# A change to a kernel

A Trainium2 kernel in Tile for eight cores. Each change is traced through the code before it is run; then its result is given, and at the end why.

## The inputs

From the reference program:

~~~python
kernel_name = 'mk_adaln_d1_jaxref_r4_ea2fef'
~~~

The reference program's inputs, by name, type and shape, before any split over the cores:

~~~text
L0_attn_x: bfloat16 [8, 512, 256]
L0_attn_ln_gamma: bfloat16 [256]
L0_attn_ln_beta: bfloat16 [256]
L0_attn_W_in: bfloat16 [1024, 256]
L0_attn_conv_w: bfloat16 [512, 1, 4]
L0_attn_conv_b: bfloat16 [512]
L0_attn_W_out: bfloat16 [256, 512]
L0_attn_A: bfloat16 [16, 16]
L0_attn_Bm: bfloat16 [16, 512]
L0_attn_Cm: bfloat16 [16, 512]
L0_ffn_w1: bfloat16 [8, 256, 1024]
L0_ffn_b1: bfloat16 [8, 1024]
L0_ffn_w2: bfloat16 [8, 1024, 256]
L0_ffn_b2: bfloat16 [8, 256]
L0_ffn_wr: bfloat16 [256, 8]
L0_ffn_br: bfloat16 [8]
L0_c: bfloat16 [8, 256]
L0_wmod: bfloat16 [256, 1536]
~~~

## The kernel

This version passes the check below. Parts that the changes do not touch are left out, as marked.

~~~python
import concourse.bass as bass
import concourse.tile as tile
from concourse import mybir
from concourse.libnrt import PhysicalAddress, get_dma_mask_from_physical, logical_to_physical_core_id
from concourse.kernels.custom_comms.operand import DstId, remote_transfer
BF = mybir.dt.bfloat16
FH = mybir.dt.float16
F32 = mybir.dt.float32
I32 = mybir.dt.int32
U32 = mybir.dt.uint32
ET = mybir.EngineType
OP = mybir.AluOpType
AF = mybir.ActivationFunctionType
AX = mybir.AxisListType
EPS = 1e-5
KEEP = set("""b1 erow slr x2 xh fin ident identh onesH iota_h pcol gsb mT c1T gT gb2 vals slot P gate ds4 b1T pcol_i vec ot_0 ot_1""".split()) | {
    f"w{m}_{e}" for m in (1, 2) for e in range(8)}
BLK = (0, 1, 4, 5)
CORES = ("core_a", "core_b", "hbm")
def input_shard_spec():
    return {
        "L0_attn_x": (CORES, None, None),
        "L0_c": (CORES, None),
    }
def kernel(tc, ins, outs):
# ... lines 26 to 30 left out
    with ExitStack() as ctx:
        cp = ctx.enter_context(tc.tile_pool(name="cp", bufs=1))
        every = cp.tile([128, 4, 8, 256], BF, name="every")
        actx = ExitStack()
        cur = {"p": cp}
        def T(name, shape, dt=F32):
            return (cp if name in KEEP else cur["p"]).tile(shape, dt, name=name)
        cur["p"] = actx.enter_context(tc.tile_pool(name="ap", bufs=1))
        wp = actx.enter_context(tc.tile_pool(name="wp", bufs=2))
# ... lines 40 to 45 left out
        wmod = T("wmod", [128, 2, 1536], BF)
# ... lines 47 to 53 left out
        nc.sync.dma_start(out=bm[:], in_=ins["L0_attn_Bm"][:, :])
        nc.sync.dma_start(out=wmod[:, :, 512:1536], in_=wmod_v[:, :, 512:1536])
        wout = T("wout", [128, 2, 512], BF)
        nc.sync.dma_start(out=wout[:], in_=wout_d[:, :].rearrange("(k p) i -> p k i", p=128))
        a_nat = T("a_nat", [16, 16], BF)
        convw = T("convw", [128, 4, 4], BF)
# ... lines 60 to 62 left out
        nc.sync.dma_start(out=vrow[0:16, :], in_=ins["L0_ffn_b2"][:, :].rearrange("e (k d) -> (e k) d", k=2))
        wr = T("wr", [128, 2, 8], BF)
        nc.sync.dma_start(out=wr[:], in_=ins["L0_ffn_wr"][:, :].rearrange("(k p) e -> p k e", p=128))
        cm = T("cm", [128, 512], BF)
        convb_h = T("convb_h", [128, 4], BF)
# ... lines 68 to 73 left out
        man = ctx.enter_context(tc.manual_schedule(engines={ET.PE, ET.DVE, ET.Activation, ET.Pool}))
        onesb = T("onesb", [128, 128], BF)
        nc.vector.memset(onesb[:], 1.0)
        onesf = T("onesf", [128, 128])
        nc.vector.memset(onesf[:], 1.0)
# ... lines 79 to 81 left out
        nc.scalar.activation(warm[:], onesf[0:1, 0:8], AF.Silu)
        ident = T("ident", [128, 128], BF)
        nc.gpsimd.affine_select(out=ident[:], in_=onesb[:], pattern=[[-1, 128]], compare_op=OP.is_equal,
                                fill=0.0, base=0, channel_multiplier=1)
        nc.gpsimd.dma_start(out=a_nat[:], in_=ins["L0_attn_A"][:, :])
        nc.gpsimd.dma_start(out=convw[:], in_=ins["L0_attn_conv_w"][:, :, :].rearrange("(p q) o k -> p q (o k)", p=128))
        sel = T("sel", [128, 128], BF)
        nc.gpsimd.affine_select(out=sel[:], in_=onesb[:], pattern=[[1, 128]], compare_op=OP.is_equal,
                                fill=0.0, base=-112, channel_multiplier=-1)
        pw_all = T("pw", [128, 9, 32])
# ... lines 92 to 101 left out
        mrow_b, m8row_b = T("mrow_b", [128, 144], BF), T("m8row_b", [128, 128], BF)
        br = T("br", [128, 8], BF)
        m64row_b = T("m64row_b", [128, 112], BF)
        for t_ in (pw_all[:], br[:], cm[:], mrow[:], m8row[:], m64row[:]):
            nc.vector.memset(t_, 0.0)
        for r_ in (mrow, m8row, m64row):
            nc.vector.tensor_copy(r_[0:16, 0:16], ident[0:16, 0:16])
        nc.gpsimd.dma_start(out=cm[0:16, :], in_=ins["L0_attn_Cm"][:, :])
        nc.gpsimd.dma_start(out=br[0:1, :], in_=ins["L0_ffn_br"][:].rearrange("(o e) -> o e", o=1))
        for t_ in (btl[:], state[:], hcar[:], mrow_b[:], m8row_b[:], m64row_b[:], xp[:, :, 0:3], c3[:], zbt[:, :, 0:112], z2[:, 0:112]):
            nc.vector.memset(t_, 0.0)
# ... lines 113 to 120 left out
        def rstd_of(var, name, between=()):
            between = list(between)
            def gap():
                if between:
                    between.pop(0)()
            n = var.shape[-1]
            ve, yi, t, r = T(name + "v", [128, n]), T(name + "i", [128, n], I32), T(name + "t", [128, n]), T(name, [128, n])
            nc.vector.tensor_scalar_add(ve[:], var, EPS)
# ... lines 129 to 134 left out
            nc.vector.scalar_tensor_tensor(out=t[:], in0=t[:], scalar=0.6122585141758884, in1=ve[:], op0=OP.mult, op1=OP.mult)
            gap()
            nc.vector.scalar_tensor_tensor(out=t[:], in0=t[:], scalar=-2.0429872213244833, in1=t[:], op0=OP.add, op1=OP.mult)
            gap()
            nc.vector.scalar_tensor_tensor(out=r[:], in0=t[:], scalar=1.8759771596373278, in1=y, op0=OP.add, op1=OP.mult)
            while between:
                gap()
            return r
        def stats(dst, src):
            st = wp.tile([128, 6], F32, name="bnst", bufs=4)
            nc.vector.bn_stats(out=st[:], in_=src)
            return lambda: nc.vector.bn_aggr(out=dst, in_=st[:])
        def gatefix(out, g, name):
            sg, ab = T(name + "s", list(g.shape)), T(name + "a", list(g.shape))
            nc.vector.tensor_scalar(out=sg[:], in0=g, scalar1=0.0, scalar2=2.0, op0=OP.is_ge, op1=OP.mult)
            nc.vector.scalar_tensor_tensor(out=ab[:], in0=g, scalar=-1.0, in1=g, op0=OP.mult, op1=OP.max)
            nc.vector.tensor_scalar_max(ab[:], ab[:], 0.25)
            nc.vector.scalar_tensor_tensor(out=out, in0=sg[:], scalar=-1.0, in1=ab[:], op0=OP.add, op1=OP.mult)
        with tc.tile_pool(name="pa", bufs=1, space=bass.MemoryType.PSUM) as pa:
            def MM():
                return pa.tile([128, 512], F32, name="mm", bufs=8)
            def TR():
                return MM()[:].bitcast(BF)[:, 0:512]
            def SM():
                return MM()[:, 0:128]
            wps = MM()
            def spin(n, after=None):
                if after is not None:
                    nc.tensor.matmul(wps[0:4, 0:4], after, after, start=True, stop=True)
                for _ in range(n):
                    nc.tensor.matmul(wps[:], ident[:], ident[:].unsqueeze(1).broadcast_to([128, 4, 128]), start=True, stop=True)
            S = T("S", [128, 2, 128], BF)
            Sf = T("Sf", [128, 2])
            Sc = T("Sc", [128, 2, 2], BF)
            def power(k):
                ps = SM()
                nc.tensor.matmul(ps[0:16, 0:16], pw[k - 1][:, 16:32], pw[k - 1][:, 0:16], start=True, stop=True)
                nc.tensor.matmul(ps[0:16, 16:32], pw[k - 1][:, 0:16], pw[k - 1][:, 16:32], start=True, stop=True)
                nc.scalar.copy(pw[k][0:16, :], ps[0:16, 0:32])
            def modmm(o, c0, w, start=True):
                for k in range(2):
                    nc.tensor.matmul(o, S[:, k, :], wmod[:, k, c0:c0 + w], start=(start and k == 0), stop=(k == 1))
            def row(r, k, have, take):
                ps = SM()
                nc.tensor.matmul(ps[0:16, 0:take * 16], pw[k][:, 0:16], r[:, 0:take * 16], start=True, stop=True)
                return lambda: nc.scalar.copy(r[0:16, have * 16:(have + take) * 16], ps[0:16, 0:take * 16])
            winT = T("winT", [128, 2, 8, 128], BF)
            def wint(hh, k):
                ps = TR()
                for q in range(4):
                    nc.tensor.transpose(ps[:, q * 128:(q + 1) * 128], win[:, hh * 4 + q, k * 128:(k + 1) * 128], ident[:])
                return lambda: nc.scalar.copy(winT[:, k, hh * 4:hh * 4 + 4, :].rearrange("p q n -> p (q n)"), ps[:])
            xT = T("xT", [128, 2, 512], BF)
            def xtr(k):
                ps = TR()
                for j in range(4):
                    nc.tensor.transpose(ps[:, j * 128:(j + 1) * 128], x[:, j, k * 128:(k + 1) * 128], ident[:])
                return lambda: nc.scalar.copy(xT[:, k, :], ps[:])
            mv1, mv2, mv3 = T("mv1", [128, 4, 2]), T("mv2", [128, 4, 2]), T("mv3", [128, 4, 2])
            sa, ca1, ga = modbc[:, 0, :], modbc[:, 1, :], modbc[:, 2, :]
            diag = T("diag", [128, 4, 128], BF)
            convwf = T("convwf", [128, 16])
            def mkdiag(lo, hi):
                for i in range(lo, hi):
                    nc.gpsimd.tensor_scalar(out=diag[:, i, :], in0=ident[:], scalar1=convwf[:, i:i + 1], scalar2=None, op0=OP.mult)
            spin(3)
            psca, pssa = MM(), MM()
            psc_ = MM()
            for k in range(2):
                nc.tensor.matmul(psc_[:, k * 128:(k + 1) * 128], c_row[0:1, k * 128:(k + 1) * 128], onesb[0:1, 0:128],
                                 start=True, stop=True)
            psA = TR()
            nc.tensor.transpose(psA[0:16, 0:16], a_nat[:], ident[0:16, 0:16])
            nc.tensor.matmul(psca[:, 0:256], o128[:], onesb[:].unsqueeze(1).broadcast_to([128, 2, 128]), start=True, stop=False)
            nc.scalar.activation(S[:], psc_[:, 0:256].rearrange("p (k n) -> p k n", k=2), AF.Silu)
            nc.scalar.copy(pw[0][0:16, 0:16], a_nat[:])
            nc.scalar.copy(pw[0][0:16, 16:32], psA[0:16, 0:16])
            nc.scalar.activation(Sf[:], psc_[:, 0:256:128], AF.Silu)
            nc.gpsimd.tensor_copy(Sc[:, :, 0], Sf[:])
            nc.gpsimd.tensor_sub(Sc[:, :, 1], Sf[:], Sc[:, :, 0])
            nc.gpsimd.tensor_copy(convwf[:], convw[:].rearrange("p q k -> p (q k)"))
            mkdiag(0, 4)
            spin(1)
            modmm(psca[:, 0:256], 256, 256, start=False)
            power(1)
            nc.scalar.copy(ca1, psca[:, 0:256])
# ... lines 221 to 231 left out
            def vmul(j):
                nc.vector.scalar_tensor_tensor(out=v[:, j, :], in0=x[:, j, :], scalar=mv1[:, j, 0:1], in1=ca1,
                                               op0=OP.subtract, op1=OP.mult)
            def hadd(j):
                nc.vector.scalar_tensor_tensor(out=h[:, j, :], in0=v[:, j, :], scalar=rs1[:, j:j + 1], in1=sa,
                                               op0=OP.mult, op1=OP.add)
            idle = lambda: None
            rs1 = rstd_of(mv1[:, :, 1], "rs1", [idle, idle, lambda: vmul(0), idle, lambda: vmul(1)])
            nc.vector.scalar_tensor_tensor(out=nb1[:], in0=mv1[:, :, 0], scalar=-1.0, in1=rs1[:], op0=OP.mult, op1=OP.mult)
# ... lines 241 to 253 left out
            w00 = wint(0, 0)
            spin(1)
            power(5)
            r3 = row(mrow, 3, 8, 1)
# ... lines 258 to 263 left out
            hadd(1)
            ag0 = stats(mv2[:, 0, :], h[:, 0, :])
            hadd(2)
            ag1 = stats(mv2[:, 1, :], h[:, 1, :])
            ag2 = stats(mv2[:, 2, :], h[:, 2, :])
            ag0()
            ag1()
            ag3 = stats(mv2[:, 3, :], h[:, 3, :])
            ag2()
            ag3()
            rs2 = rstd_of(mv2[:, :, 1], "rs2")
            nb2 = T("nb2", [128, 4])
            nc.vector.scalar_tensor_tensor(out=nb2[:, 3:4], in0=mv2[:, 3, 0:1], scalar=-1.0, in1=rs2[:, 3:4], op0=OP.mult, op1=OP.mult)
            hn = T("hn", [128, 4, 256], BF)
            for j in range(3):
                nc.vector.tensor_scalar(out=hn[:, j, :], in0=h[:, j, :], scalar1=mv2[:, j, 0:1], scalar2=rs2[:, j:j + 1],
                                        op0=OP.subtract, op1=OP.mult)
            w01 = wint(0, 1)
            spin(1)
            power(6)
            r8b = row(m8row, 5, 4, 4)
            nc.scalar.copy(m64row[0:16, 16:32], pw[6][0:16, 16:32])
            r8b()
            w01()
            w10 = wint(1, 0)
            spin(1)
            power(7)
            w10()
            w11 = wint(1, 1)
            psv = TR()
            nc.tensor.transpose(psv[:, 0:20], vrow[0:20, :], ident[0:20, 0:20])
            bmT = T("bmT", [128, 4, 16], BF)
            psb = TR()
            for q in range(4):
                nc.tensor.transpose(psb[:, q * 16:(q + 1) * 16], bm[:, q:512:4], ident[0:16, 0:16])
            power(8)
            nc.scalar.copy(vec[:], psv[:, 0:20])
            nc.scalar.copy(bmT[:].rearrange("p q s -> p (q s)"), psb[:, 0:64])
            psg = MM()
            modmm(psg[:, 0:256], 512, 256)
            nc.scalar.activation(hn[:, 3, :], h[:, 3, :], AF.Identity, bias=nb2[:, 3:4], scale=rs2[:, 3:4])
            psb2 = MM()
            for q in range(4):
                nc.tensor.matmul(psb2[0:16, 0:256], bmT[:, q, :], win[:, q, :], start=(q == 0), stop=(q == 3))
# ... lines 308 to 310 left out
            for k in (1, 0):
                for j in range(4):
                    nc.tensor.transpose(psx[k][:, j * 128:(j + 1) * 128], hn[:, j, k * 128:(k + 1) * 128], ident[:])
            gaf = T("gaf", [128, 256])
            nc.vector.tensor_scalar(out=xnT[:, 0, :], in0=psx[0][:], scalar1=gam[:, 0:1], scalar2=bet[:, 0:1], op0=OP.mult, op1=OP.add)
# ... lines 316 to 318 left out
            for k in range(2):
                ps = SM()
                nc.tensor.matmul(ps[:, 0:128], btl[:, k * 128:(k + 1) * 128], mrow[:, 0:128], start=True, stop=True)
                zc.append(ps)
            ra()
            for k in range(2):
                nc.scalar.copy(zbt[:, k, 112:240], zc[k][:, 0:128])
            gatefix(gaf[:], ga, "gfr")
            def xproj(q):
                ps = MM()
                for k in range(2):
                    nc.tensor.matmul(ps[:], winT[:, k, q, :], xnT[:, k, :], start=(k == 0), stop=(k == 1))
                nc.scalar.copy(xp[:, q, 3:515], ps[:])
# ... lines 332 to 334 left out
            def zproj(q):
                psz = MM()
                for k in range(2):
                    nc.tensor.matmul(psz[:], winT[:, k, 4 + q, :], xnT[:, k, :], start=(k == 0), stop=(k == 1))
                nc.scalar.activation(tz[:, q, :], psz[:], AF.Tanh, scale=0.5)
            def conv(q):
                psc = MM()
                for tap in range(4):
                    nc.tensor.matmul(psc[:], diag[:, q * 4 + tap, :], xp[:, q, tap:tap + 512], start=(tap == 0), stop=(tap == 3))
                nc.scalar.activation(xc[:, q, :], psc[:], AF.Silu, bias=convb[:, q:q + 1])
            def dconv(q):
                tp = [wp.tile([128, 512], BF, name=f"tp{i}", bufs=2) for i in range(4)]
                def taps():
                    for tap in range(4):
                        nc.vector.tensor_scalar(out=tp[tap][:], in0=xp[:, q, tap:tap + 512],
                                                scalar1=convwf[:, q * 4 + tap:q * 4 + tap + 1], scalar2=None, op0=OP.mult)
                def sums():
                    nc.vector.tensor_add(tp[0][:], tp[0][:], tp[1][:])
                    nc.vector.tensor_add(tp[2][:], tp[2][:], tp[3][:])
                    nc.vector.tensor_add(tp[0][:], tp[0][:], tp[2][:])
                return taps, sums, lambda: nc.scalar.activation(xc[:, q, :], tp[0][:], AF.Silu, bias=convb[:, q:q + 1])
            nc.gpsimd.tensor_copy(mrow_b[0:16, :], mrow[0:16, :])
            nc.gpsimd.tensor_copy(m8row_b[0:16, :], m8row[0:16, :])
# ... lines 358 to 373 left out
            s1 = T("s1", [128, 64], BF)
            ps = SM()
            n = 0
            for i in range(8):
# ... lines 378 to 380 left out
                    n += 1
            nc.scalar.copy(s1[:], ps[:, 0:64])
            ps2 = SM()
            nc.tensor.matmul(ps2[:, 0:128], sel[:], m8row_b[:], start=True, stop=True)
            nc.scalar.copy(z2[:, 112:240], ps2[:, 0:128])
            w11()
            xproj(2)
            z3 = T("z3", [128, 112], BF)
            ps3 = SM()
            nc.tensor.matmul(ps3[:, 0:112], sel[:], m64row_b[:], start=True, stop=True)
            nc.scalar.copy(z3[:], ps3[:, 0:112])
            s2 = T("s2", [128, 8], BF)
            ps = SM()
            for i in range(8):
                nc.tensor.matmul(ps[:, 0:8], z2[:, (7 - i) * 16:(7 - i) * 16 + 128], s1[:, i:64:8], start=(i == 0), stop=(i == 7))
            nc.scalar.copy(s2[:], ps[:, 0:8])
            a1()
            c1_()
            psT = SM()
            for c in range(12):
                for k in range(2):
                    nc.tensor.matmul(psT[:, c * 2:c * 2 + 2], wmod[:, k, c * 128:(c + 1) * 128], Sc[:, k, :], start=(k == 0), stop=(k == 1))
            ps = SM()
            for k in range(7):
                nc.tensor.matmul(ps[0:16, k + 1:8], z3[:, k * 16:(k + 1) * 16], s2[:, 0:7 - k], start=(k == 0), stop=(k == 6),
                                 skip_group_check=True)
            nc.scalar.copy(c3[0:16, 1:8], ps[0:16, 1:8])
            t3()
            mT = T("mT", [128, 12])
            nc.vector.reduce_sum(mT[:], psT[:, 0:24].rearrange("p (c v) -> p c v", v=2), axis=AX.X)
            saT, sbT = mT[:, 0:2], mT[:, 6:8]
            zproj(1)
            ps = SM()
            for jc in range(1, 8):
                nc.tensor.matmul(ps[0:16, jc * 8:(jc + 1) * 8], ident[:, (jc - 1) * 16:jc * 16], s2[:], start=(jc == 1), stop=False,
                                 skip_group_check=True)
            for jc in range(8):
                nc.tensor.matmul(ps[0:16, jc * 8:(jc + 1) * 8], m8row_b[:, jc * 16:(jc + 1) * 16], c3[:], start=False, stop=True,
                                 skip_group_check=True)
            nc.scalar.copy(hcar[0:16].rearrange("p c j -> p j c"), ps[0:16, 0:64].rearrange("p (j c) -> p j c", j=8))
            c1T = T("c1T", [128, 2, 2])
            nc.vector.tensor_scalar_add(c1T[:], mT[:].rearrange("p (a b k) -> p a b k", a=2, b=3)[:, :, 1, :], 1.0)
            ca1T, cb1T = c1T[:, 0, :], c1T[:, 1, :]
            gT = T("gT", [128, 2, 2])
            gatefix(gT[:], mT[:].rearrange("p (a b k) -> p a b k", a=2, b=3)[:, :, 2, :], "gfc")
            gaT, gbT = gT[:, 0, :], gT[:, 1, :]
            a3()
            zproj(3)
            c3_()
            dg = T("dg", [128, 2, 128], BF)
            for k in range(2):
                nc.gpsimd.tensor_scalar(out=dg[:, k, :], in0=ident[:], scalar1=gaT[:, k:k + 1], scalar2=0.5, op0=OP.mult, op1=OP.mult)
            def bc8(v):
                return v.unsqueeze(2).broadcast_to([128, 2, 8])
            C = T("C", [128, 2, 32])
            wg, wg2 = T("wg", [128, 2, 8]), T("wg2", [128, 2, 8])
            rA, rG = T("rA", [128, 2, 2, 32], BF), T("rG", [128, 2, 2, 8], BF)
            kc = T("kc", [128, 4, 8])
            nc.gpsimd.tensor_tensor(out=C[:, :, 0:8], in0=wr[:], in1=bc8(cb1T), op=OP.mult)
            nc.gpsimd.tensor_tensor(out=C[:, :, 24:32], in0=wr[:], in1=bc8(sbT), op=OP.mult)
            nc.gpsimd.tensor_tensor(out=wg[:], in0=C[:, :, 0:8], in1=bc8(gaT), op=OP.mult)
            nc.gpsimd.tensor_tensor(out=C[:, :, 8:16], in0=wg[:], in1=bc8(ca1T), op=OP.mult)
            nc.gpsimd.tensor_tensor(out=C[:, :, 16:24], in0=wg[:], in1=bc8(saT), op=OP.mult)
            nc.gpsimd.tensor_scalar(out=wg2[:], in0=wg[:], scalar1=0.5, scalar2=None, op0=OP.mult)
            nc.gpsimd.tensor_copy(rA[:, :, 0, :], C[:])
            nc.gpsimd.tensor_copy(rG[:, :, 0, :], wg2[:])
            nc.gpsimd.tensor_sub(rA[:, :, 1, :], C[:], rA[:, :, 0, :])
            nc.gpsimd.tensor_sub(rG[:, :, 1, :], wg2[:], rG[:, :, 0, :])
            t2()
            ps = MM()
            for j in range(8):
                nc.tensor.matmul(ps[0:16, j * 64:(j + 1) * 64], ident[:, j * 16:(j + 1) * 16], s1[:], start=(j == 0), stop=False,
                                 skip_group_check=True)
            for j in range(8):
                nc.tensor.matmul(ps[0:16, j * 64:(j + 1) * 64], mrow_b[:, (j + 1) * 16:(j + 2) * 16],
                                 hcar[:].rearrange("p c j -> p (c j)"), start=False, stop=True, skip_group_check=True)
            nc.scalar.copy(state[0:16].rearrange("p n j -> p j n"), ps[0:16, :].rearrange("p (j n) -> p j n", j=8))
            state_f = state[:].rearrange("p n j -> p (n j)")
            a2()
            conv(0)
            zproj(0)
            c2_()
            def gate(q):
                psy = MM()
                nc.tensor.matmul(psy[:], ident[:], xc[:, q, :], start=True, stop=False)
                nc.tensor.matmul(psy[:], cm[:, q:512:4], state_f, start=False, stop=True)
                nc.vector.scalar_tensor_tensor(out=yT[:, q, :], in0=tz[:, q, :], scalar=1.0, in1=psy[:], op0=OP.add, op1=OP.mult)
            woutT = T("woutT", [128, 4, 256], BF)
            def woutt(k):
                ps = MM()
                for q in range(4):
                    nc.tensor.matmul(ps[:, q * 128:(q + 1) * 128], wout[:, k, q:512:4], dg[:, k, :], start=True, stop=True)
                return lambda: nc.scalar.copy(woutT[:, :, k * 128:(k + 1) * 128], ps[:].rearrange("p (q n) -> p q n", q=4))
            gate(1)
            gate(3)
            zproj(2)
            wt0 = woutt(0)
            wt0()
            wt1 = woutt(1)
            wt1()
            nc.scalar.activation(warm[:], onesf[0:1, 0:8], AF.Gelu)
            gate(0)
            psk = SM()
            for v_ in range(2):
                for k in range(2):
                    nc.tensor.matmul(psk[:, 0:32], onesb[:], rA[:, k, v_, :], start=(k == 0 and v_ == 0), stop=False, skip_group_check=True)
            nc.tensor.matmul(psk[:, 24:32], onesb[:], br[:], start=False, stop=True, skip_group_check=True)
            psw = SM()
            for q in range(4):
                for k in range(2):
                    nc.tensor.matmul(psw[:, q * 16:(q + 1) * 16], wout[:, k, q:512:4], rG[:, k].rearrange("p v e -> p (v e)"),
                                     start=(k == 0), stop=(k == 1))
            gate(2)
            ww, wwb = T("ww", [128, 4, 8]), T("wwb", [128, 4, 2, 8], BF)
            XW = T("XW", [128, 4, 16])
            nc.vector.reduce_sum(ww[:], psw[:, 0:64].rearrange("p (q v e) -> p q e v", q=4, v=2), axis=AX.X)
            nc.scalar.copy(kc[:].rearrange("p a e -> p (a e)"), psk[:, 0:32])
            csum, csp, cst, lb = [kc[:, i, :].unsqueeze(1).broadcast_to([128, 4, 8]) for i in range(4)]
            iota_h = T("iota_h", [128, 512], FH)
            iota_i = T("iota_i", [128, 512], I32)
            pcol_i = T("pcol_i", [128, 4], I32)
            nc.gpsimd.iota(iota_i[:], pattern=[[1, 512]], base=0, channel_multiplier=0)
            nc.gpsimd.iota(pcol_i[:], pattern=[[128, 4]], base=0, channel_multiplier=1)
            before = T("before", [128, 128], BF)
            nc.gpsimd.affine_select(out=before[:], in_=onesb[:], pattern=[[1, 128]], compare_op=OP.is_gt,
                                    fill=0.0, base=0, channel_multiplier=-1)
            iota8 = T("iota8", [128, 8])
            pcol = T("pcol", [128, 4])
            identh = T("identh", [128, 128], FH)
            onesH = T("onesH", [128, 128], FH)
            nc.gpsimd.tensor_copy(iota8[:], iota_i[:, 0:8])
            nc.gpsimd.tensor_copy(iota_h[:], iota_i[:])
            nc.gpsimd.tensor_copy(pcol[:], pcol_i[:])
            nc.gpsimd.tensor_copy(onesH[:], onesb[:])
            nc.gpsimd.tensor_copy(identh[:], ident[:])
            gb2 = T("gb2", [128, 8, 2])
            for dt_ in range(2):
                nc.gpsimd.tensor_scalar(out=gb2[:, :, dt_], in0=vec[:, dt_:16:2], scalar1=gbT[:, dt_:dt_ + 1], scalar2=None, op0=OP.mult)
            nc.gpsimd.memset(b1[:], 0.0)
            nc.gpsimd.dma_start(out=b1[0:8, :], in_=ins["L0_ffn_b1"][:, :])
            gsb = T("gsb", [128, 2, 1024], BF)
            nc.gpsimd.memset(gsb[:, :, 512:1024], 0.0)
            ots = [T(f"ot_{i}", [128, 2, 512], BF) for i in range(2)]
            for o in ots:
                nc.gpsimd.memset(o[:], 0.0)
            erow = T("erow", [128, 8, 512], BF)
            nc.gpsimd.tensor_copy(erow[:], ident[:, 0:8].unsqueeze(2).broadcast_to([128, 8, 512]))
            def tok(v):
                return v.unsqueeze(2).broadcast_to([128, 4, 8])
            px = [MM(), MM()]
            psl = SM()
            pxj = [px[j // 2][:, (j % 2) * 256:(j % 2) * 256 + 256] for j in range(4)]
            def outp(j, q):
                nc.tensor.matmul(pxj[j], yT[:, q, j * 128:(j + 1) * 128], woutT[:, q, :], start=(q == 1 and j % 2 == 0), stop=False,
                                 skip_group_check=True)
            psX = SM()
            for j in range(4):
                for k in range(2):
                    nc.tensor.matmul(psX[:, j * 32:(j + 1) * 32].rearrange("p (v e) -> p v e", v=2), xT[:, k, j * 128:(j + 1) * 128], rA[:, k, :, 0:16],
                                     start=(k == 0), stop=(k == 1))
            nc.vector.reduce_sum(XW[:], psX[:].rearrange("p (j v e) -> p j e v", j=4, v=2), axis=AX.X)
            nc.vector.tensor_copy(wwb[:, :, 0, :], ww[:])
            nc.vector.tensor_sub(wwb[:, :, 1, :], ww[:], wwb[:, :, 0, :])
            LA, Lt = T("LA", [128, 4, 8]), T("Lt", [128, 4, 8])
            nc.vector.tensor_tensor(out=LA[:], in0=csp, in1=tok(mv1[:, :, 0]), op=OP.mult)
            nc.vector.tensor_tensor(out=Lt[:], in0=XW[:, :, 0:8], in1=cst, op=OP.add)
            nc.vector.tensor_sub(LA[:], XW[:, :, 8:16], LA[:])
            nc.vector.tensor_tensor(out=LA[:], in0=LA[:], in1=tok(rs1[:]), op=OP.mult)
            nc.vector.tensor_add(LA[:], LA[:], Lt[:])
            for q in (1, 3, 0):
                for j in range(4):
                    outp(j, q)
            for j in range(4):
                nc.tensor.matmul(pxj[j], ident[:], xga[:, j, :], start=False, stop=False, skip_group_check=True)
            for j2 in (0, 2):
                for j in (j2, j2 + 1):
                    outp(j, 2)
            for j in range(4):
                for q in range(4):
                    nc.tensor.matmul(psl[:, j * 16:(j + 1) * 16], yT[:, q, j * 128:(j + 1) * 128],
                                     wwb[:, q].rearrange("p v e -> p (v e)"), start=(q == 0), stop=(q == 3))
            ag = [stats(mv3[:, j, :], pxj[j]) for j in range(2)]
            spin(2)
            ag += [stats(mv3[:, j, :], pxj[j]) for j in range(2, 4)]
            for f in ag:
# ... lines 566 to 569 left out
            Lm = T("Lm", [128, 4, 8])
            spin(3, mv3[:].rearrange("p j v -> p (j v)")[:, 0:4])
            rs3 = rstd_of(mv3[:, :, 1], "rs3", [
                lambda: nc.vector.reduce_sum(Lt[:], psl[:, 0:64].rearrange("p (j v e) -> p j e v", j=4, v=2), axis=AX.X),
                lambda: nc.vector.tensor_tensor(out=Lm[:], in0=csum, in1=tok(mv3[:, :, 0]), op=OP.mult),
                lambda: nc.vector.tensor_add(LA[:], LA[:], Lt[:]),
                lambda: None,
                lambda: nc.vector.tensor_sub(LA[:], LA[:], Lm[:]),
            ])
            spin(1, rs3[:])
            nb3 = T("nb3", [128, 4])
            nc.vector.tensor_tensor(out=LA[:], in0=LA[:], in1=tok(rs3[:]), op=OP.mult)
            nc.vector.scalar_tensor_tensor(out=nb3[:], in0=mv3[:, :, 0], scalar=-1.0, in1=rs3[:], op0=OP.mult, op1=OP.mult)
            nc.vector.tensor_tensor(out=lg[:], in0=LA[:], in1=lb, op=OP.add)
            spin(2, lg[:, 0, 0:4])
            for j in range(4):
                nc.scalar.activation(xh[:, j, :], pxj[j], AF.Identity, bias=nb3[:, j:j + 1], scale=rs3[:, j:j + 1])
            mx, ix = T("mx", [128, 4, 8]), T("ix", [128, 4, 8], U32)
            for j in range(4):
                nc.vector.max(mx[:, j, :], lg[:, j, :])
            for j in range(4):
                nc.vector.max_index(ix[:, j, :], mx[:, j, :], lg[:, j, :])
            oc = T("oc", [128, 4, 16], BF)
            i8b = iota8[:].unsqueeze(1).broadcast_to([128, 4, 8])
            ixb = ix[:, :, 0].unsqueeze(2).broadcast_to([128, 4, 8])
            nc.vector.tensor_tensor(out=oc[:, :, 0:8], in0=i8b, in1=ixb, op=OP.is_equal)
            nc.vector.tensor_tensor(out=oc[:, :, 8:16], in0=i8b, in1=ixb, op=OP.is_gt)
            psr, pst = SM(), SM()
            for i in range(4):
                nc.tensor.matmul(psr[:, 0:32], onesb[:], oc[:, i, 8:16].unsqueeze(1).broadcast_to([128, 4, 8]), start=(i == 0), stop=False,
                                 skip_group_check=True)
            for i in range(3):
                nc.tensor.matmul(psr[:, (i + 1) * 8:32], onesb[:], oc[:, i, 0:8].unsqueeze(1).broadcast_to([128, 3 - i, 8]),
                                 start=False, stop=False, skip_group_check=True)
            nc.tensor.matmul(psr[:, 0:32].rearrange("p (j e) -> p j e", j=4), before[:], oc[:, :, 0:8], start=False, stop=True,
                             skip_group_check=True)
            for j in range(4):
                nc.tensor.matmul(pst[:, 0:16], onesb[:], oc[:, j, :], start=(j == 0), stop=(j == 3))
            b1T = T("b1T", [128, 4, 8])
            psB = TR()
            for n, i in enumerate(BLK):
                nc.tensor.transpose(psB[:, n * 128:(n + 1) * 128], b1[:, i * 128:(i + 1) * 128], ident[:])
            nc.scalar.copy(b1T[:], psB[:].rearrange("p (n e) -> p n e", n=4)[:, :, 0:8])
            sl3 = T("sl3", [128, 4, 8])
# ... lines 614 to 616 left out
            slr = T("slr", [128, 512], FH)
            nc.vector.reduce_sum(slot[:], sl3[:], axis=AX.X)
            nc.vector.tensor_scalar_max(vals[:, 0:8], pst[0:1, 0:8], 48.0)
            nc.vector.tensor_copy(vals[:, 8:16], pst[0:1, 8:16])
            P = T("P", [128, 4, 512], BF)
            for j in range(4):
                nc.vector.tensor_scalar(out=P[:, j, :], in0=iota_h[:], scalar1=slot[:, j:j + 1], scalar2=None, op0=OP.is_equal)
            why = "counts of 512 tokens computed on this core"
            def counts(eng, *shape):
                _, v = nc.values_load_multi_w_load_instructions(vals[0:1, 0:8], engines=[eng.engine], min_val=48, max_val=512,
                                                                skip_runtime_bounds_check_because=why)
                def setup(e):
                    eng.move_shape([eng.shape_register(e)], [[(1, v[e]), *shape]])
                    if eng is nc.scalar and e >= 2:
                        eng.move_shape([eng.shape_register(8 + e)], [[(1, v[e]), (1, 1), (1, 1), (1, 1)]])
                for e in range(2 if eng is nc.scalar else 8):
                    setup(e)
                return setup
            _, vb = nc.values_load_multi_w_load_instructions(vals[0:1, 8:16], engines=[ET.DVE], min_val=0, max_val=512,
                                                             skip_runtime_bounds_check_because=why)
# ... lines 637 to 639 left out
            for j in range(4):
                nc.vector.tensor_scalar(out=ds4[:, j, :], in0=identh[:], scalar1=slot[:, j:j + 1], scalar2=None, op0=OP.mult)
            pg = [MM(), MM(), MM(), MM()]
            pieces = [(0, 0, 512), (1, 0, 256), (1, 256, 128), (1, 384, 128)]
            for i, (k, c, w) in enumerate(pieces):
# ... lines 645 to 657 left out
        cur["p"] = ctx.enter_context(tc.tile_pool(name="mp", bufs=1, reuse_waits="tile"))
        wp = ctx.enter_context(tc.tile_pool(name="wm", bufs=2, reuse_waits="tile"))
        OT = [T(f"OT{i}", [128, 1024], BF) for i in range(2)]
        PT = T("PT", [128, 4, 512], BF)
        with tc.tile_pool(name="pm", bufs=1, space=bass.MemoryType.PSUM) as pm:
            def W(dt=F32):
                return pm.tile([128, 2, 512], F32, name="w", bufs=3)
            def Q():
                return pm.tile([128, 512], F32, name="q", bufs=2)
            hms, ges = {}, {}
            def window(e):
                ges[e] = wp.tile([128, 2, 512], BF, name="ge", bufs=3)
                nc.vector.tensor_copy(ges[e][:], gsb[:, :, bass.ds(vb[e], 512)])
            def up(e, lo, hi):
# ... lines 672 to 675 left out
                if lo == 0:
                    hms[e] = wp.tile([128, 8, 512], BF, name="hm", bufs=2)
# ... lines 678 to 740 left out
            O = T("O", [128, 4, 256], BF)
# ... lines 742 to 766 left out
                def route(src_logical, dst_logical):
                    node = arm.node_id_4 & 1
                    a = logical_to_physical_core_id(src_logical % 128, node, trn_type="TRN2")
                    b = logical_to_physical_core_id(dst_logical % 128, node, trn_type="TRN2")
                    return PhysicalAddress.from_phys(b), get_dma_mask_from_physical(a, b)
# ... lines 772 to 786 left out
~~~

## The check

Each version is built for the chip and then run in the instruction-level simulator with its race detector on. The run must end, and the outputs must be finite and agree with the reference within bounds. A version can fail by a data race, a semaphore race, a deadlock, NaN or inf, wrong values, a read of memory that it has not written, or a refusal by the build. The simulator fills memory that was never written with NaN and refuses most reads of bytes that still belong to an earlier tile. Tile gives a tile its slot at its first write; tiles of one tag take their slots in the order in which the code first writes them, while other ready work may be reordered; a deadlock over slots is found when the kernel is built.

## Change 1, to the kernel above

~~~diff
--- before.py
+++ after.py
@@ -150,6 +150,14 @@
             nc.vector.scalar_tensor_tensor(out=ab[:], in0=g, scalar=-1.0, in1=g, op0=OP.mult, op1=OP.max)
             nc.vector.tensor_scalar_max(ab[:], ab[:], 0.25)
             nc.vector.scalar_tensor_tensor(out=out, in0=sg[:], scalar=-1.0, in1=ab[:], op0=OP.add, op1=OP.mult)
+        def gatefix_pool(out, g, name):
+            sg, ab = T(name + "s", list(g.shape)), T(name + "a", list(g.shape))
+            nc.gpsimd.tensor_scalar(out=ab[:], in0=g, scalar1=-1.0, scalar2=None, op0=OP.mult)
+            nc.gpsimd.tensor_scalar(out=sg[:], in0=g, scalar1=0.0, scalar2=2.0, op0=OP.is_ge, op1=OP.mult)
+            nc.gpsimd.tensor_tensor(out=ab[:], in0=ab[:], in1=g, op=OP.max)
+            nc.gpsimd.tensor_scalar(out=sg[:], in0=sg[:], scalar1=1.0, scalar2=None, op0=OP.subtract)
+            nc.gpsimd.tensor_scalar(out=ab[:], in0=ab[:], scalar1=0.25, scalar2=None, op0=OP.max)
+            nc.gpsimd.tensor_tensor(out=out, in0=sg[:], in1=ab[:], op=OP.mult)
         with tc.tile_pool(name="pa", bufs=1, space=bass.MemoryType.PSUM) as pa:
             def MM():
                 return pa.tile([128, 512], F32, name="mm", bufs=8)
@@ -279,14 +287,45 @@
                 nc.vector.tensor_scalar(out=hn[:, j, :], in0=h[:, j, :], scalar1=mv2[:, j, 0:1], scalar2=rs2[:, j:j + 1],
                                         op0=OP.subtract, op1=OP.mult)
             w01 = wint(0, 1)
-            spin(1)
+            psT = SM()
+            for c in range(12):
+                for k in range(2):
+                    nc.tensor.matmul(psT[:, c * 2:c * 2 + 2], wmod[:, k, c * 128:(c + 1) * 128], Sc[:, k, :], start=(k == 0), stop=(k == 1))
+            psTs = T("psTs", [128, 24])
+            nc.scalar.copy(psTs[:], psT[:, 0:24])
+            mT = T("mT", [128, 12])
+            nc.gpsimd.tensor_add(mT[:], psTs[:, 0:24:2], psTs[:, 1:24:2])
+            saT, sbT = mT[:, 0:2], mT[:, 6:8]
+            c1T = T("c1T", [128, 2, 2])
+            nc.gpsimd.tensor_scalar_add(c1T[:], mT[:].rearrange("p (a b k) -> p a b k", a=2, b=3)[:, :, 1, :], 1.0)
+            ca1T, cb1T = c1T[:, 0, :], c1T[:, 1, :]
+            gT = T("gT", [128, 2, 2])
+            gatefix_pool(gT[:], mT[:].rearrange("p (a b k) -> p a b k", a=2, b=3)[:, :, 2, :], "gfc")
+            gaT, gbT = gT[:, 0, :], gT[:, 1, :]
+            dg = T("dg", [128, 2, 128], BF)
+            for k in range(2):
+                nc.gpsimd.tensor_scalar(out=dg[:, k, :], in0=ident[:], scalar1=gaT[:, k:k + 1], scalar2=0.5, op0=OP.mult, op1=OP.mult)
+            def bc8(v):
+                return v.unsqueeze(2).broadcast_to([128, 2, 8])
+            C = T("C", [128, 2, 32])
+            wg, wg2 = T("wg", [128, 2, 8]), T("wg2", [128, 2, 8])
+            rA, rG = T("rA", [128, 2, 2, 32], BF), T("rG", [128, 2, 2, 8], BF)
+            nc.gpsimd.tensor_tensor(out=C[:, :, 0:8], in0=wr[:], in1=bc8(cb1T), op=OP.mult)
+            nc.gpsimd.tensor_tensor(out=C[:, :, 24:32], in0=wr[:], in1=bc8(sbT), op=OP.mult)
+            nc.gpsimd.tensor_tensor(out=wg[:], in0=C[:, :, 0:8], in1=bc8(gaT), op=OP.mult)
+            nc.gpsimd.tensor_tensor(out=C[:, :, 8:16], in0=wg[:], in1=bc8(ca1T), op=OP.mult)
+            nc.gpsimd.tensor_tensor(out=C[:, :, 16:24], in0=wg[:], in1=bc8(saT), op=OP.mult)
+            nc.gpsimd.tensor_scalar(out=wg2[:], in0=wg[:], scalar1=0.5, scalar2=None, op0=OP.mult)
+            nc.gpsimd.tensor_copy(rA[:, :, 0, :], C[:])
+            nc.gpsimd.tensor_copy(rG[:, :, 0, :], wg2[:])
+            nc.gpsimd.tensor_sub(rA[:, :, 1, :], C[:], rA[:, :, 0, :])
+            nc.gpsimd.tensor_sub(rG[:, :, 1, :], wg2[:], rG[:, :, 0, :])
             power(6)
             r8b = row(m8row, 5, 4, 4)
             nc.scalar.copy(m64row[0:16, 16:32], pw[6][0:16, 16:32])
             r8b()
             w01()
             w10 = wint(1, 0)
-            spin(1)
             power(7)
             w10()
             w11 = wint(1, 1)
@@ -396,19 +435,26 @@
             nc.scalar.copy(s2[:], ps[:, 0:8])
             a1()
             c1_()
-            psT = SM()
-            for c in range(12):
+            psK = MM()
+            psk, psw, psX = psK[:, 0:32], psK[:, 32:96], psK[:, 128:256]
+            for v_ in range(2):
                 for k in range(2):
-                    nc.tensor.matmul(psT[:, c * 2:c * 2 + 2], wmod[:, k, c * 128:(c + 1) * 128], Sc[:, k, :], start=(k == 0), stop=(k == 1))
+                    nc.tensor.matmul(psk[:, 0:32], onesb[:], rA[:, k, v_, :], start=(k == 0 and v_ == 0), stop=False, skip_group_check=True)
+            nc.tensor.matmul(psk[:, 24:32], onesb[:], br[:], start=False, stop=True, skip_group_check=True)
+            for q in range(4):
+                for k in range(2):
+                    nc.tensor.matmul(psw[:, q * 16:(q + 1) * 16], wout[:, k, q:512:4], rG[:, k].rearrange("p v e -> p (v e)"),
+                                     start=(k == 0), stop=(k == 1))
+            for j in range(4):
+                for k in range(2):
+                    nc.tensor.matmul(psX[:, j * 32:(j + 1) * 32].rearrange("p (v e) -> p v e", v=2), xT[:, k, j * 128:(j + 1) * 128], rA[:, k, :, 0:16],
+                                     start=(k == 0), stop=(k == 1))
             ps = SM()
             for k in range(7):
                 nc.tensor.matmul(ps[0:16, k + 1:8], z3[:, k * 16:(k + 1) * 16], s2[:, 0:7 - k], start=(k == 0), stop=(k == 6),
                                  skip_group_check=True)
             nc.scalar.copy(c3[0:16, 1:8], ps[0:16, 1:8])
             t3()
-            mT = T("mT", [128, 12])
-            nc.vector.reduce_sum(mT[:], psT[:, 0:24].rearrange("p (c v) -> p c v", v=2), axis=AX.X)
-            saT, sbT = mT[:, 0:2], mT[:, 6:8]
             zproj(1)
             ps = SM()
             for jc in range(1, 8):
@@ -417,35 +463,12 @@
             for jc in range(8):
                 nc.tensor.matmul(ps[0:16, jc * 8:(jc + 1) * 8], m8row_b[:, jc * 16:(jc + 1) * 16], c3[:], start=False, stop=True,
                                  skip_group_check=True)
+            kxw = T("kxw", [128, 256])
             nc.scalar.copy(hcar[0:16].rearrange("p c j -> p j c"), ps[0:16, 0:64].rearrange("p (j c) -> p j c", j=8))
-            c1T = T("c1T", [128, 2, 2])
-            nc.vector.tensor_scalar_add(c1T[:], mT[:].rearrange("p (a b k) -> p a b k", a=2, b=3)[:, :, 1, :], 1.0)
-            ca1T, cb1T = c1T[:, 0, :], c1T[:, 1, :]
-            gT = T("gT", [128, 2, 2])
-            gatefix(gT[:], mT[:].rearrange("p (a b k) -> p a b k", a=2, b=3)[:, :, 2, :], "gfc")
-            gaT, gbT = gT[:, 0, :], gT[:, 1, :]
+            nc.scalar.copy(kxw[:], psK[:, 0:256])
             a3()
             zproj(3)
             c3_()
-            dg = T("dg", [128, 2, 128], BF)
-            for k in range(2):
-                nc.gpsimd.tensor_scalar(out=dg[:, k, :], in0=ident[:], scalar1=gaT[:, k:k + 1], scalar2=0.5, op0=OP.mult, op1=OP.mult)
-            def bc8(v):
-                return v.unsqueeze(2).broadcast_to([128, 2, 8])
-            C = T("C", [128, 2, 32])
-            wg, wg2 = T("wg", [128, 2, 8]), T("wg2", [128, 2, 8])
-            rA, rG = T("rA", [128, 2, 2, 32], BF), T("rG", [128, 2, 2, 8], BF)
-            kc = T("kc", [128, 4, 8])
-            nc.gpsimd.tensor_tensor(out=C[:, :, 0:8], in0=wr[:], in1=bc8(cb1T), op=OP.mult)
-            nc.gpsimd.tensor_tensor(out=C[:, :, 24:32], in0=wr[:], in1=bc8(sbT), op=OP.mult)
-            nc.gpsimd.tensor_tensor(out=wg[:], in0=C[:, :, 0:8], in1=bc8(gaT), op=OP.mult)
-            nc.gpsimd.tensor_tensor(out=C[:, :, 8:16], in0=wg[:], in1=bc8(ca1T), op=OP.mult)
-            nc.gpsimd.tensor_tensor(out=C[:, :, 16:24], in0=wg[:], in1=bc8(saT), op=OP.mult)
-            nc.gpsimd.tensor_scalar(out=wg2[:], in0=wg[:], scalar1=0.5, scalar2=None, op0=OP.mult)
-            nc.gpsimd.tensor_copy(rA[:, :, 0, :], C[:])
-            nc.gpsimd.tensor_copy(rG[:, :, 0, :], wg2[:])
-            nc.gpsimd.tensor_sub(rA[:, :, 1, :], C[:], rA[:, :, 0, :])
-            nc.gpsimd.tensor_sub(rG[:, :, 1, :], wg2[:], rG[:, :, 0, :])
             t2()
             ps = MM()
             for j in range(8):
@@ -480,21 +503,11 @@
             wt1()
             nc.scalar.activation(warm[:], onesf[0:1, 0:8], AF.Gelu)
             gate(0)
-            psk = SM()
-            for v_ in range(2):
-                for k in range(2):
-                    nc.tensor.matmul(psk[:, 0:32], onesb[:], rA[:, k, v_, :], start=(k == 0 and v_ == 0), stop=False, skip_group_check=True)
-            nc.tensor.matmul(psk[:, 24:32], onesb[:], br[:], start=False, stop=True, skip_group_check=True)
-            psw = SM()
-            for q in range(4):
-                for k in range(2):
-                    nc.tensor.matmul(psw[:, q * 16:(q + 1) * 16], wout[:, k, q:512:4], rG[:, k].rearrange("p v e -> p (v e)"),
-                                     start=(k == 0), stop=(k == 1))
             gate(2)
             ww, wwb = T("ww", [128, 4, 8]), T("wwb", [128, 4, 2, 8], BF)
             XW = T("XW", [128, 4, 16])
-            nc.vector.reduce_sum(ww[:], psw[:, 0:64].rearrange("p (q v e) -> p q e v", q=4, v=2), axis=AX.X)
-            nc.scalar.copy(kc[:].rearrange("p a e -> p (a e)"), psk[:, 0:32])
+            nc.vector.reduce_sum(ww[:], kxw[:, 32:96].rearrange("p (q v e) -> p q e v", q=4, v=2), axis=AX.X)
+            kc = kxw[:, 0:32].rearrange("p (a e) -> p a e", a=4)
             csum, csp, cst, lb = [kc[:, i, :].unsqueeze(1).broadcast_to([128, 4, 8]) for i in range(4)]
             iota_h = T("iota_h", [128, 512], FH)
             iota_i = T("iota_i", [128, 512], I32)
@@ -533,12 +546,7 @@
             def outp(j, q):
                 nc.tensor.matmul(pxj[j], yT[:, q, j * 128:(j + 1) * 128], woutT[:, q, :], start=(q == 1 and j % 2 == 0), stop=False,
                                  skip_group_check=True)
-            psX = SM()
-            for j in range(4):
-                for k in range(2):
-                    nc.tensor.matmul(psX[:, j * 32:(j + 1) * 32].rearrange("p (v e) -> p v e", v=2), xT[:, k, j * 128:(j + 1) * 128], rA[:, k, :, 0:16],
-                                     start=(k == 0), stop=(k == 1))
-            nc.vector.reduce_sum(XW[:], psX[:].rearrange("p (j v e) -> p j e v", j=4, v=2), axis=AX.X)
+            nc.vector.reduce_sum(XW[:], kxw[:, 128:256].rearrange("p (j v e) -> p j e v", j=4, v=2), axis=AX.X)
             nc.vector.tensor_copy(wwb[:, :, 0, :], ww[:])
             nc.vector.tensor_sub(wwb[:, :, 1, :], ww[:], wwb[:, :, 0, :])
             LA, Lt = T("LA", [128, 4, 8]), T("Lt", [128, 4, 8])
~~~

### Trace

1. The diff, in order.
- Hunk 1 defines `gatefix_pool`: six GpSimd operations on two small float32 tiles, `sg` and `ab`.
- Hunk 2 moves the `psT` matmuls (tag `mm`, 24 columns) up after `wint(0, 1)`, adds `psTs` [128, 24] and moves `mT`, `c1T`, `gT`, `dg`, `C`, `wg`, `wg2`, `rA`, `rG` there. Two `spin(1)` calls go.
- Hunk 3 puts `psk`, `psw`, `psX` into one `mm` tile `psK`, at columns 0:32, 32:96 and 128:256.
- Hunk 4 adds `kxw` [128, 256] and `nc.scalar.copy(kxw[:], psK[:, 0:256])`, and removes the old later blocks and the `kc` tile.
- Hunk 5 removes the old `psk` and `psw` tiles, reads `ww` from `kxw[:, 32:96]` and makes `kc` a view of `kxw[:, 0:32]`.
- Hunk 6 removes the old `psX` and reads `XW` from `kxw[:, 128:256]`.

2. Does `gatefix_pool` compute what `gatefix` did? The old code has `sg = 2*(g>=0)`, `ab = max(-g, g)`, `ab = max(ab, 0.25)`, `out = (sg - 1)*ab`. The new one writes `ab = -g`, `sg = 2*(g>=0)`, `ab = max(ab, g)`, `sg = sg - 1`, `ab = max(ab, 0.25)`, `out = sg*ab`. For g = -0.1 both give -0.25; for g = 0 both give 0.25. The values are equal.

3. May GpSimd take these operands? The Trainium skill's PSUM page says that GpSimd cannot touch PSUM. `nc.gpsimd.tensor_add(mT[:], psTs[:, 0:24:2], psTs[:, 1:24:2])` reads `psTs`, an SBUF tile that ScalarE fills by `nc.scalar.copy(psTs[:], psT[:, 0:24])`. Everything after it is in SBUF too. Each operation stays in its partitions, so each core reads only what it wrote itself, and Tile adds any waits. Legal.

4. Are the 24 columns of `psT` all written? c = 0 writes 0:2, c = 6 writes 12:14, c = 11 writes 22:24. Each c is a closed group of k = 0, 1. A later start clears bits of the bank, not data, and no group is open at that time. The copy reads 0:24 exactly. The even and odd columns are the two parts that `reduce_sum` over `v=2` used to add.

5. Who writes the moved block's inputs before it? `Sc` is written by `nc.gpsimd.tensor_copy(Sc[:, :, 0], Sf[:])` and the `tensor_sub` after it, far above. `wmod[:, :, 512:1536]` has its DMA in the printed lines; its first 512 columns are filled in left-out lines, and `modmm(psca[:, 0:256], 256, 256, ...)` already reads part of them. `wr`, `wout` and `ident` are written near the top. `br` has a memset and a DMA before this point. `xT` is filled by left-out calls of `xtr`; its use is now much earlier than before, but still after `xproj` and the scan's `s1` and `s2`, and nothing printed puts its writer later.

6. Can the engines wait in a circle? PE does `psT` after `wint(0, 1)`; ScalarE copies it before the copies of `power(6)`; Pool then computes through `rG`. None of those PE or ScalarE steps needs a Pool result from this block. PE first needs `rA` and `rG` at `psK`, and Pool needs nothing of that later part for them. No cycle appears here.

7. Can the eight `mm` slots run out? Around hunk 2 the tiles live are `wps`, the pending `w01`, `psT`, then the one of `power(6)` and the one of `r8b`, with at most a few held by left-out lines. `psT` is freed by its copy before `power(6)` copies. At hunk 3 the tile `psK` is live through `ps`, `t3()`, `zproj(1)` and the `hcar` `ps`; the readers of these are issued before the `kxw` copy or do not depend on it. Three old tiles become one. No exhaustion follows from the printed lines.

8. Does sharing one bank spoil the sums? `psk` starts once, at v_ = 0, k = 0, and ends with the `br` matmul on 24:32. Only then does `psw` start with q = 0 at 32:48; q = 3 ends at 96. Its starts clear the bits of the whole bank, but `psk` is complete and its data stay. `psX` starts after `psw` is done: j = 0 writes 128:160, j = 3 writes 224:256. PE completes matmuls in program order, so no open group is cut. The sums hold.

9. Which columns of `psK` exist when `nc.scalar.copy(kxw[:], psK[:, 0:256])` reads? Columns 0:32 come from `psk`, 32:96 from `psw` (4 × 16 = 64), 128:256 from `psX` (4 × 32 = 128). That is 224 of 256. Columns 96:128, bytes 384 to 511 of each partition's bank, have no writer under `psK`. Is there a memset or another matmul on them? `psK` is named only in its allocation, the slice line and this copy. Nothing fills the gap.

10. What do those 32 columns hold? `psK` is a late tile of a tag with `bufs=8`; the `spin`, `wint` and `xproj` tiles precede it, so its slot had an earlier tenant. Those bytes are either left from that tenant or never written. A start flag clears bits only, leaving the data in place. The simulator refuses most reads of bytes of an earlier tile, and fresh bytes are never-written memory, NaN.

11. Is the gap harmless because no one uses it? Later reads take `kxw[:, 0:32]`, `kxw[:, 32:96]` and `kxw[:, 128:256]`, so no value from 96:128 reaches an output. But the copy itself reads the bytes, on every schedule. Earlier partial reads printed, `ps[:, 0:64]`, `ps[0:16, 1:8]`, `psv[:, 0:20]`, keep to columns written, so this is a new kind of read.

12. The remaining places. `kc` as a rearranged view has the four groups of eight in the same order as before. `ww` and `XW` keep their rearrangements. `kxw` adds 1 KiB per partition, `psTs` 96 bytes, and `kc` leaves; growth is small. The removed `spin` calls write only `wps`, whose values nobody consumes in the printed lines.

13. Weighing. Arithmetic, engines, slots and accumulation all close. One fault remains and is met on every schedule: the ScalarE copy of `psK[:, 0:256]` takes in 96:128, which `psK` never wrote. It should stop the run as a read of unwritten or stale PSUM, before any output.

Verdict before the run: it reads memory that it has not written, or goes out of bounds (chance of passing: 6 in 100).

### Result

The version was refused by the build.

~~~text
AssertionError: tensor_tensor on nc.gpsimd: max with in0 dt.float32, in1 dt.float32 and out dt.float32 has no Pool-engine datapath: with a floating-point out the Pool engine runs only pow, or add, subtract and mult on floating-point inputs (neuron-cc: NCC_IBIR766 "the Pool engine only supports pow/add/subtract/mult for float TensorTensor", or NCC_IXCG966 / NCC_IXCG083 when in0 is a 32- or 64-bit integer); use nc.vector.tensor_tensor
~~~

## Trying a fix

The message names a `tensor_tensor` on `nc.gpsimd` with `max`, all operands float32: the Pool engine runs only pow, add, subtract and mult there. That is `nc.gpsimd.tensor_tensor(out=ab[:], in0=ab[:], in1=g, op=OP.max)` in change 1's `gatefix_pool`, the maximum of -g and g. It is the only Pool `tensor_tensor` printed with `max`. This repair is to supply |g| within that list and keep the work on Pool. The sign `sg - 1` is already 1 or -1, so `g * (sg - 1)` is |g| exactly; the subtraction only has to come first, and the negation goes. The build stopped before the simulator could reach a second fault, the one of step 9: `psK` columns 96:128 are read unwritten. Copying 0:96 and 128:256 separately leaves them out.

~~~diff
--- before.py
+++ after.py
@@ -153,8 +153,7 @@
         def gatefix_pool(out, g, name):
             sg, ab = T(name + "s", list(g.shape)), T(name + "a", list(g.shape))
-            nc.gpsimd.tensor_scalar(out=ab[:], in0=g, scalar1=-1.0, scalar2=None, op0=OP.mult)
             nc.gpsimd.tensor_scalar(out=sg[:], in0=g, scalar1=0.0, scalar2=2.0, op0=OP.is_ge, op1=OP.mult)
-            nc.gpsimd.tensor_tensor(out=ab[:], in0=ab[:], in1=g, op=OP.max)
             nc.gpsimd.tensor_scalar(out=sg[:], in0=sg[:], scalar1=1.0, scalar2=None, op0=OP.subtract)
+            nc.gpsimd.tensor_tensor(out=ab[:], in0=sg[:], in1=g, op=OP.mult)
             nc.gpsimd.tensor_scalar(out=ab[:], in0=ab[:], scalar1=0.25, scalar2=None, op0=OP.max)
             nc.gpsimd.tensor_tensor(out=out, in0=sg[:], in1=ab[:], op=OP.mult)
@@ -466,5 +465,6 @@
             kxw = T("kxw", [128, 256])
             nc.scalar.copy(hcar[0:16].rearrange("p c j -> p j c"), ps[0:16, 0:64].rearrange("p (j c) -> p j c", j=8))
-            nc.scalar.copy(kxw[:], psK[:, 0:256])
+            nc.scalar.copy(kxw[:, 0:96], psK[:, 0:96])
+            nc.scalar.copy(kxw[:, 128:256], psK[:, 128:256])
             a3()
             zproj(3)
~~~

Every Pool `tensor_tensor` in `gatefix_pool` is now a mult, and the values equal the old ones, g = 0 included. The two copies read 96 and 128 written columns, and later reads of `kxw` stay inside them. Remaining risks are the Pool `tensor_scalar` with `max`, which the build had not reached, the writers of `xT` and `wmod` in left-out lines, and the slots of tag `mm`. None shows a fault in the printed lines, so passing is likely. Chance of passing: 84 in 100.

The patched version passed the check.

The run confirms that the patched version builds and passes in the simulator; it was not run on a chip. The patch cures the refusal and keeps all that change 1 moved. It gives up the single ScalarE copy of `psK`. That hunk was not tested alone, so the run does not prove that 96:128 would have failed. Laying `psX` directly behind `psw` would also close the gap, with one copy.

## Why change 1 failed

The build's rule decides the case: with a floating-point out, a Pool `tensor_tensor` has only pow, or add, subtract and mult on floating-point inputs. Before the change the maximum in `gatefix` ran on `nc.vector`, as `op1=OP.max` of a `scalar_tensor_tensor`. The `OP.max` against the constant 0.25 is a `tensor_scalar`, and the patched version builds with it on Pool.

The version was refused while being built, so no program came out of it.

The trace in hindsight. Step 3 went wrong. It asked "May GpSimd take these operands?", tested only PSUM access and cross-core reads, and ended "Legal" without going through the operations. Step 2 had written out `ab = max(ab, g)`, but tested it for value only. The printed kernel gives a hint: its Pool `tensor_tensor` and `tensor_sub` calls use mult and subtract, while the maximum of two float tensors in `gatefix` sits on `nc.vector`. The exact list of operations is in the message; the exact integer add on the Trainium skill's GPSIMD page does not bear on floats.

Steps 9 to 11 found a second defect: `psK` has no writer for columns 96:128, yet `psK[:, 0:256]` is copied. The patched version copies 0:96 and 128:256 apart, 96 + 128 = 224 columns, all written. The simulator's reaction to the gap was never seen, because the build stopped first. Step 13's "Arithmetic, engines, slots and accumulation all close" is false for engines, and so is its "One fault remains", since the refused maximum was another. A build refusal precedes any simulated read.

To carry over. When elementwise work moves from VectorE to GpSimd, check each call's form, operation and dtypes: by the message, a floating-point Pool `tensor_tensor` has pow, add, subtract and mult, and no max. Rank such a refusal ahead of any fault that only the simulator could meet.
